# A change to a kernel

A Trainium2 kernel in raw Bass. Each change is traced through the code before it is run; then its result is given, and at the end why.

## The inputs

The reference program's inputs, by name, type and shape:

~~~text
x: float32 [4, 512, 128]
ctx_1024: float32 [4, 154, 128]
mask_BxSxS2_bk1: bool [4, 512, 154]
L0_ffn_w1: float32 [512, 128]
L0_ffn_conv_w: float32 [512, 1, 3]
L0_ffn_conv_b: float32 [512]
L0_ffn_w2: float32 [128, 512]
L1_xattn_Wq: float32 [128, 128]
L1_xattn_bq: float32 [128]
L1_xattn_Wk: float32 [128, 128]
L1_xattn_bk: float32 [128]
L1_xattn_Wv: float32 [128, 128]
L1_xattn_bv: float32 [128]
L1_xattn_Wo: float32 [128, 128]
L1_xattn_bo: float32 [128]
L1_ffn_centroids: float32 [8, 128]
L1_ffn_Wp: float32 [128, 128]
L1_ffn_bp: float32 [128]
L1_ffn_W1: float32 [8, 128, 512]
L1_ffn_b1: float32 [8, 512]
L1_ffn_W2: float32 [8, 512, 128]
L1_ffn_b2: float32 [8, 128]
~~~

## The kernel

This version passes the check below. Parts that the changes do not touch are left out, as marked.

~~~python
from contextlib import ExitStack
import numpy as np
import concourse.bass as bass
from concourse import mybir
F32 = mybir.dt.float32
F16 = mybir.dt.float16
U8 = mybir.dt.uint8
U32 = mybir.dt.uint32
ALU = mybir.AluOpType
ACT = mybir.ActivationFunctionType
AX_X = mybir.AxisListType.X
P = 128
BATCH, SEQ, D = 4, 512, 128
KEYS = 154
HEADS, HD = 16, 8
GROUPS, PER_GROUP = 4, 4
TILES = SEQ // P
REST = KEYS - P
QUAD = 32
HIDDEN = 512
CH = HIDDEN // P
EXPERTS = 8
ROUND = 12582912.0
# ... lines 24 to 48 stand in the diff
    def at(self, b, k):
        return b * self.per + (k + self.first)
def build(nc, x, ctxt, ctx_km, mask_tm, mask_t, w1t, conv_w, conv_b, w2t, wq_t, bq, wk_t, bk, bk_col, wv_t, bv,
          wo_t, bo, cent, wp, bp_col, moe_w1, moe_b1, moe_w2, moe_b2, ident_in, blocks_in, iota_in, out):
    with ExitStack() as ctx:
        def sb(name, shape, dt=F32):
            return ctx.enter_context(nc.sbuf_tensor(name, shape, dt))
        def sem(name):
            return ctx.enter_context(nc.semaphore(name))
        def sig(name, per, first=0):
            return Signal(sem(name), per, first)
        ident = sb("ident", [P, P])
        ident16 = sb("ident16", [P, P], F16)
        mask_diag = sb("mask_diag", [P, P], F16)
# ... lines 63 to 70 stand in the diff
        w_mean = sb("w_mean", [P, 2])
# ... lines 72 to 78 left out
        wp_s = sb("wp_s", [P, D])
# ... lines 80 to 83 left out
        bp_s = sb("bp_s", [P, 1])
# ... lines 85 to 87 left out
        cent_t = sb("cent_t", [P, EXPERTS])
        cent_t_sq = sb("cent_t_sq", [P, EXPERTS])
        c_norm = sb("c_norm", [P, EXPERTS])
        c_rest = sb("c_rest", [P, EXPERTS])
# ... lines 92 to 95 left out
        eb2 = sb("eb2", [EXPERTS, D])
# ... lines 97 to 113 left out
        q_hi = sb("q_hi", [P, TILES, D], F16)
# ... lines 115 to 121 stand in the diff
        attn_t = sb("attn_t", [P, SEQ])
        gate = sb("gate", [P, 1])
# ... lines 124 to 128 left out
        xn = sb("xn", [P, TILES, D])
        xn_t = sb("xn_t", [P, SEQ])
# ... lines 131 to 133 left out
        x3 = sb("x3", [P, TILES, D])
        y_sum = sb("y_sum", [P, TILES, D])
# ... lines 136 to 140 left out
        xq_t = sb("xq_t", [P, SEQ], F16)
# ... lines 142 to 148 stand in the diff
        hq_t = sb("hq_t", [P, TILES, CH, P], F16)
        x_hi = sb("x_hi", [P, SEQ], F16)
        x_lo = sb("x_lo", [P, SEQ], F16)
        z_t = sb("z_t", [P, SEQ])
        z_sq = sb("z_sq", [P, SEQ])
        u = sb("u", [P, TILES, EXPERTS])
        r1 = sb("r1", [P, 8, TILES])
        r8 = sb("r8", [P, 8, TILES, EXPERTS])
        best = sb("best", [P, TILES, 8])
        best_i = sb("best_i", [P, TILES, 8], U32)
        best_f = sb("best_f", [P, TILES, 8])
        comb = sb("comb", [P, TILES, EXPERTS])
        comb_t = sb("comb_t", [EXPERTS, SEQ])
        hidden = sb("hidden", [P, 2, CH, SEQ])
        ew1_raw = hidden[:].rearrange("p r c t -> p (r c t)")
        ps = ctx.enter_context(nc.psum_tensor("ps", [P, 8 * 512], F32))
        def bank(i, n=1):
            return ps[:, 512 * i:512 * (i + n)]
# ... lines 167 to 169 left out
        s_bit_w = sem("s_bitnet_weights_loaded")
# ... lines 171 to 173 left out
        s_exp_rest = sem("s_expert_rest_loaded")
# ... lines 175 to 184 left out
        s_ew1_lo = sem("s_expert_w1_low")
# ... lines 186 to 192 stand in the diff
        v_ready = [sig(f"values_ready{l}", 5) for l in range(2)]
# ... lines 194 to 200 left out
        ln_out = [sig(f"ln_out{n}", TILES) for n in range(4)]
# ... lines 202 to 208 left out
        shift = [sig(f"shift_features{l}", 2 * TILES) for l in range(2)]
# ... lines 210 to 213 left out
        pv = [sig(f"weighted_values{l}", GROUPS) for l in range(2)]
# ... lines 215 to 217 left out
        x1_out = sig("x1_ready", 1)
# ... lines 219 to 245 left out
        x3_out = sig("x3_ready", 1)
        xn2_tr = sig("xn_transposed2", 1)
        xn2_out = sig("xn_t_ready2", 2)
        xlo_out = sig("x_lo_ready", 1)
# ... lines 250 to 255 stand in the diff
        b2_mm = sig("expert_bias_product", 1)
# ... lines 257 to 259 left out
        y_used = sig("expert_output_added", 1 + TILES * EXPERTS)
        def wait(eng, signal, b, k):
            eng.wait_ge(signal.sem, signal.at(b, k))
# ... lines 263 to 268 stand in the diff
                sp.dma_start(ctx_k[:], ctx_km[b]).then_inc(ctx_loaded.sem, 16)
# ... lines 270 to 286 stand in the diff
                nc.gpsimd.memset(t[:].rearrange("p a b -> p (a b)").bitcast(F32), 0.0).then_inc(s_pool_set, 1)
            nc.gpsimd.memset(kv_bias[:], 0.0).then_inc(s_bias_set, 1)
            pool.dma_start(ident[:], ident_in).then_inc(s_const, 16)
# ... lines 290 to 329 left out
        def _(act):
# ... lines 331 to 333 left out
            act.dma_start(bo_s[:], bo.partition_broadcast(P)).then_inc(s_proj_w, 16)
# ... lines 335 to 340 stand in the diff
                        e, c = divmod(n, CH)
                        wait(act, h_mm, m, n + 1)
                        if e >= 2:
                            wait(act, y_mm, m, e - 1)
                        nc.scalar.activation(hidden[:, e % 2, c], bank(5), ACT.Gelu, bias=eb1[:, n:n + 1],
                                             scale=1.0 / W1_SCALE).then_inc(gelu.sem, 1)
            def turn(b, experts):
                def experts_at(point, part=slice(None)):
                    if experts:
                        gelus(b - 1, EXPERT_SPANS[point][part])
# ... lines 351 to 368 left out
                def attention(l):
                    wait(act, q_split[l], b, 1)
                    for part in (slice(0, HD), slice(2 * HD, 3 * HD)):
                        nc.scalar.activation(q_feat[:, :, :, part], q_hi[:].rearrange("p t (h d) -> p t h d", d=HD),
                                             ACT.Copy).then_inc(q_hi2[l].sem, 1)
                    wait(act, qh_t[l], b, 1)
                    nc.scalar.activation(q_hi_t[:], bank16(4)[:, 0:SEQ], ACT.Copy).then_inc(qh_out[l].sem, 1)
                    def q_operand(t):
                        wait(act, qf_t[l], b, t + 1)
# ... lines 378 to 396 stand in the diff
                wait(act, ctx_loaded, b, 32)
                act.wait_ge(s_memset, 7)
                values(0, ctx_k[:])
                k_operands(0)
# ... lines 401 to 409 stand in the diff
                experts_at("quant")
                wait(act, xq_tr, b, 1)
                nc.scalar.activation(xq_t[:], bank16(0)[:, 0:SEQ], ACT.Copy).then_inc(xqt_out.sem, 1)
# ... lines 413 to 425 left out
                for t in range(TILES):
                    wait(act, hq_tr, b, t + 1)
                    nc.scalar.activation(hq_t[:, t].rearrange("p c k -> p (c k)"), bank16(4)[:, 0:HIDDEN],
                                         ACT.Copy).then_inc(hqt_out.sem, 1)
                experts_at("norm2")
                wait(act, kv_out, b, 1)
# ... lines 432 to 458 stand in the diff
                then(nc.vector.tensor_scalar(root.bitcast(I32), a.bitcast(I32), 1, None, ALU.logical_shift_right))
                then(nc.vector.tensor_scalar(root.bitcast(I32), root.bitcast(I32), -1, RSQRT_GUESS, ALU.mult, ALU.add))
                for _ in range(NEWTON):
                    then(nc.vector.tensor_tensor(t, root, root, ALU.mult))
                    then(nc.vector.scalar_tensor_tensor(out=t, in0=t, scalar=-0.5, in1=a, op0=ALU.mult, op1=ALU.mult))
                    then(nc.vector.scalar_tensor_tensor(out=root, in0=t, scalar=1.5, in1=root, op0=ALU.add,
                                                        op1=ALU.mult))
# ... lines 466 to 486 left out
# ... lines 487 to 495 stand in the diff
                                    ALU.max).then_inc(s_bit, 1)
            dve.wait_ge(s_bit, 3)
            nc.vector.reciprocal(w_scale[:], w_mean[:]).then_inc(s_bit, 1)
# ... lines 499 to 507 stand in the diff
                dve.wait_ge(s_bit, done + 2)
                nc.vector.tensor_scalar(bit, raw, -1.0, None, ALU.max).then_inc(s_bit, 1)
# ... lines 510 to 530 left out
            next_centroid_step(nc.vector.tensor_scalar(c_norm[:], bank(2)[:, 0:EXPERTS], 0.99, None, ALU.min))
# ... lines 532 to 537 stand in the diff
                    for t in range(TILES):
                        wait(dve, y_used, m, 1 if e == 0 else 1 + TILES * (e - 1) + t + 1)
                        nc.vector.scalar_tensor_tensor(out=y_sum[:, t], in0=bank(6 + e % 2)[:, t * D:(t + 1) * D],
                                                       scalar=comb[:, t, e:e + 1], in1=y_sum[:, t], op0=ALU.mult,
                                                       op1=ALU.add).then_inc(y_used.sem, 1)
# ... lines 543 to 551 stand in the diff
                    nc.vector.memset(gate[:], 0.0)
                    for t in range(TILES):
                        nc.vector.bn_aggr(mean_var[:, t], moments[:, t]).then_inc(ln_mom[n].sem, 1)
                    wait(dve, ln_mom[n], b, 2 * TILES)
                    count = [0]
                    def then(instruction):
                        count[0] += 1
                        instruction.then_inc(ln_rstd[n].sem, 1)
                        wait(dve, ln_rstd[n], b, count[0])
                    then(nc.vector.tensor_scalar(newton[:, 0], mean_var[:, :, 1], LN_EPS, shrink, ALU.add, ALU.mult))
                    inverse_root(then, newton[:, 0], rstd[:], newton[:, 1])
                    assert count[0] == LN_STEPS
                    for t in range(TILES):
                        nc.vector.tensor_scalar(dst[:, t], src[:, t], mean_var[:, t, 0:1], rstd[:, t:t + 1],
                                                ALU.subtract, ALU.mult).then_inc(ln_out[n].sem, 1)
                    wait(dve, ln_out[n], b, TILES)
                def split_q(l):
                    nc.vector.tensor_copy(q_hi[:], q_f[:]).then_inc(q_split[l].sem, 1)
                    wait(dve, q_split[l], b, 1)
# ... lines 571 to 577 stand in the diff
                            (h0, n), _ = MAX_HEADS[2 * p], MAX_HEADS[2 * p + 1]
# ... lines 579 to 584 left out
                        nc.vector.tensor_copy(q_feat[:, t, :, 3 * HD], neg_max[:, t]).then_inc(shift[l].sem, 1)
# ... lines 586 to 598 stand in the diff
                    o = bank(0, 4).rearrange("p (s f) -> p s f", f=QUAD)
                    nc.vector.reciprocal(denom[:], o[:, :, HD]).then_inc(attn_out[l].sem, 1)
# ... lines 601 to 605 left out
# ... lines 606 to 619 stand in the diff
# ... lines 620 to 622 left out
                nc.vector.reciprocal(a_scale[:], top[:]).then_inc(xq_scale.sem, 1)
# ... lines 624 to 629 left out
                nc.vector.reciprocal(a_step[:], a_scale[:]).then_inc(xq_scale.sem, 1)
                wait(dve, xq_out, b, TILES)
                nc.vector.tensor_scalar(xq[:], x_whole[:], ROUND, None, ALU.subtract).then_inc(xq_out.sem, 1)
                wait(dve, xq_scale, b, 5)
# ... lines 634 to 639 stand in the diff
                    nc.vector.tensor_tensor(h_pad[:, c, 1:SEQ + 1], bank(c), step_row[:],
# ... lines 641 to 686 left out
                nc.vector.scalar_tensor_tensor(out=q_f[:], in0=bank(0).rearrange("p (t d) -> p t d", t=TILES),
                                               scalar=HD ** -0.5, in1=bq_s[:].unsqueeze(1).broadcast_to([P, TILES, D]),
# ... lines 689 to 772 stand in the diff
            pe.wait_ge(s_memset, 7)
            pe.wait_ge(s_bit, 2)
            nc.tensor.matmul(bank(0)[:, 0:2], ones[:], abs_sums[:], start=True, stop=True).then_inc(s_wsum, 1)
            pe.wait_ge(s_cent, CENTROID_STEPS - 5)
            nc.tensor.transpose(bank(1)[:, 0:EXPERTS], cent_s[:], ident[0:EXPERTS, 0:EXPERTS]).then_inc(s_cent_pe, 1)
            pe.wait_ge(s_cent, CENTROID_STEPS - 3)
# ... lines 779 to 784 stand in the diff
                        wait(pe, xlo_out, m, 1)
                        pe.wait_ge(s_ew1_lo, 1)
                        pe.wait_ge(s_exp_rest, 48)
# ... lines 788 to 808 left out
            def turn(b, experts):
                def experts_at(point):
                    if experts:
                        expert_steps(b - 1, EXPERT_SPANS[point])
# ... lines 813 to 832 left out
                def weighted_values(l, g):
# ... lines 834 to 838 left out
                    for c in range(2):
                        for j in range(PER_GROUP):
# ... lines 841 to 847 stand in the diff
                    wait(pe, q_split[l], b, 1)
                    for t in range(TILES):
                        mm = nc.tensor.transpose(bank16(4)[:, t * P:(t + 1) * P], q_hi[:, t], ident16[:])
# ... lines 851 to 855 left out
                    def feature_transposes(t):
                        wait(pe, shift[l], b, 2 * t + 2)
                        if t == 0:
                            wait(pe, q_hi2[l], b, 2)
                            wait(pe, q_split[l], b, 2)
                        if t >= 1:
                            wait(pe, q_out[l], b, t)
                        for g in range(GROUPS):
                            mm = nc.tensor.transpose(bank16(4)[:, g * P:(g + 1) * P],
                                                     q_feat[:, t, 4 * g:4 * g + 4, :].rearrange("p h f -> p (h f)"),
                                                     ident16[:])
                        mm.then_inc(qf_t[l].sem, 1)
                    for t in range(TILES):
                        for p in range(3):
# ... lines 870 to 872 left out
                            for s in range(2):
                                h0, n = MAX_HEADS[2 * p + s]
                                dst = bank(2 * (m % 2) + s)[:, 0:n * KEYS]
                                mm = nc.tensor.matmul(dst, q_hi_t[:, t * P:(t + 1) * P],
                                                      k_blocks[l][:, h0:h0 + n, :].rearrange("p h k -> p (h k)"),
                                                      start=True, stop=(l == 1))
                                if l == 0:
                                    mm = nc.tensor.matmul(dst.rearrange("p (h k) -> p h k", k=KEYS), mask_diag[:],
# ... lines 881 to 896 stand in the diff
                        weighted_values(l, g)
                    wait(pe, o_out[l], b, GROUPS)
                    for t in range(TILES):
                        for g in range(GROUPS):
# ... lines 901 to 928 stand in the diff
                nc.tensor.matmul(bank(4), ones[:], step_diag[:].rearrange("p t k -> p (t k)"), start=True,
# ... lines 930 to 965 left out
                transposed(bank(4), xn).then_inc(xn1_tr.sem, 1)
                wait(pe, xn1_out, b, 1)
                for t in range(TILES):
# ... lines 969 to 975 stand in the diff
                for t in range(TILES):
                    mm = nc.tensor.matmul(bank(0)[:, t * D:(t + 1) * D], attn_t[:, t * P:(t + 1) * P], wo_s[:],
# ... lines 978 to 1009 stand in the diff
# ... lines 1010 to 1050 left out
~~~

## The check

Each version is built for the chip and then run in the instruction-level simulator with its race detector on. The run must end, and the outputs must be finite and agree with the reference within bounds. A version can fail by a data race, a semaphore race, a deadlock, NaN or inf, wrong values, a read of memory that it has not written, or a refusal by the build. The simulator fills memory that was never written with NaN and refuses most reads of bytes that still belong to an earlier tile.

## Change 1, to the kernel above

~~~diff
--- before.py
+++ after.py
@@ -24,25 +24,28 @@
 W1_SCALE = 256.0
 MASKED = -10000.0
 LN_EPS = 1e-5
+RING = 16
 PAIRS = (CH + 1) * GROUPS // 2
 I32 = mybir.dt.int32
 RSQRT_GUESS = 1597463007
 NEWTON = 3
 LN_STEPS = 3 + 3 * NEWTON
 CENTROID_STEPS = 11 + 3 * NEWTON
-ROUTE_STEPS = 38 + 2 * (2 + 3 * NEWTON)
+DISTANCE_STEPS = 17 + 2 + 3 * NEWTON
+RANK_STEPS = DISTANCE_STEPS + 2 + 3 * NEWTON + 2 + 2 * TILES
+ROUTE_STEPS = RANK_STEPS + 10
 MAX_HEADS = ((0, 3), (3, 3), (6, 3), (9, 3), (12, 2), (14, 2))
-EXPERT_STEPS = {"keys": 3, "max0_0": 1, "max0_1": 1, "max0_2": 1, "shift0": 1, "quant": 7, "conv": 5, "hq": 3,
-                "norm2": 4, "max1_0": 1, "max1_1": 1, "max1_2": 1, "shift1": 1, "norm3": 6}
+EXPERT_STEPS = {"keys": 3, "max0_0": 1, "max0_1": 1, "max0_2": 1, "max0_3": 1, "quant": 7, "conv": 4, "hq": 4,
+                "norm2": 4, "query1": 2, "max1_0": 1, "max1_1": 1, "max1_2": 1, "max1_3": 1, "out1": 1, "norm3": 3}
 LAST_STEP = EXPERTS * CH + TILES
 assert sum(EXPERT_STEPS.values()) == LAST_STEP
 EXPERT_SPANS = {}
 for _name, _n in EXPERT_STEPS.items():
     _at = sum(len(_r) for _r in EXPERT_SPANS.values())
     EXPERT_SPANS[_name] = range(_at, _at + _n)
-EXPERT_SPANS["all"] = range(LAST_STEP)
-def experts_due(end):
-    return EXPERTS if end == LAST_STEP else max(0, -(-(end - 3 * TILES) // TILES))
+EXPERT_ADDS = {name: range(e, e + 1) for e, name in
+               enumerate(("quant", "steps", "conv", "hq", "norm2", "shift1", "exp1", "norm3"))}
+LATE = 12
 class Signal:
     def __init__(self, sem, per, first=0):
         self.sem, self.per, self.first = sem, per, first
@@ -63,8 +66,6 @@
         ones = sb("ones", [P, P])
         head_blocks = sb("head_blocks", [P, HEADS])
         iota8 = sb("iota8", [P, EXPERTS])
-        w1_raw = sb("w1_raw", [P, HIDDEN])
-        w2_raw = sb("w2_raw", [P, CH, D])
         bit_w1 = sb("bit_w1", [P, HIDDEN], F16)
         bit_w2 = sb("bit_w2", [P, CH, D], F16)
         abs_sums = sb("abs_sums", [P, 2])
@@ -115,7 +116,9 @@
         q_hi_t = sb("q_hi_t", [P, SEQ], F16)
         q_op = sb("q_op", [P, GROUPS, SEQ], F16)
         neg_max = sb("neg_max", [P, TILES, HEADS])
-        probs = sb("probs", [P, 10, SEQ])
+        probs = sb("probs", [P, RING, SEQ])
+        w1_raw = probs[:, 0, :]
+        w2_raw = probs[:, 1, :].rearrange("p (c d) -> p c d", c=CH)
         o_t = sb("o_t", [P, GROUPS, SEQ])
         denom = sb("denom", [P, TILES * HEADS])
         attn = sb("attn", [P, TILES, D])
@@ -142,7 +145,7 @@
         step_diag = sb("step_diag", [P, TILES, P])
         step_row = sb("step_row", [P, SEQ])
         h_pad = sb("h_pad", [P, CH, SEQ + 2])
-        h_conv = sb("h_conv", [P, CH, SEQ])
+        h_conv = probs[:, CH:2 * CH, :]
         h_tanh = probs[:, 0:CH, :]
         h_whole = o_t
         hq = sb("hq", [P, TILES, HIDDEN], F16)
@@ -186,7 +189,7 @@
         x_loaded = sig("x_loaded", 16)
         ctx_loaded = sig("ctx_loaded", 32)
         mask_loaded = sig("mask_loaded", 32)
-        stored = sig("stored", 16)
+        stored = sig("stored", 16, 16)
         masks = sig("masks_converted", 2)
         kb_ready = [sig(f"k_blocks_ready{l}", 1) for l in range(2)]
         kf_ready = [sig(f"k_features_ready{l}", 3) for l in range(2)]
@@ -250,6 +253,7 @@
         z_mm = sig("z_product", 1)
         z_out = sig("z_ready", 2)
         dots = sig("centroid_dots", 1)
+        dots_out = sig("centroid_dots_copied", 2)
         route = sig("routing_steps", ROUTE_STEPS)
         comb_tr = sig("comb_transposed", 1)
         combt_out = sig("comb_t_ready", 1)
@@ -263,6 +267,7 @@
         block = ctx.enter_context(nc.Block())
         @block.sync
         def _(sp):
+            sp.sem_inc(stored.sem, 16)
             def load_batch(b):
                 sp.dma_start(x_in[:], x[b].rearrange("(t p) d -> p t d", p=P)).then_inc(x_loaded.sem, 16)
                 sp.dma_start(ctx_t[:], ctxt[b]).then_inc(ctx_loaded.sem, 16)
@@ -270,17 +275,27 @@
                 sp.dma_start(m_tok8[:], mask_tm[b].rearrange("(t p) k -> p t k", p=P)).then_inc(mask_loaded.sem, 16)
                 sp.dma_start(m_key8[:], mask_t[b]).then_inc(mask_loaded.sem, 16)
             load_batch(0)
-            sp.dma_start(w1_raw[:], w1t).then_inc(s_bit_w, 16)
-            sp.dma_start(w2_raw[:], w2t.rearrange("(c p) d -> p c d", p=P)).then_inc(s_bit_w, 16)
+            sp.dma_start(w1_raw, w1t).then_inc(s_bit_w, 16)
+            sp.dma_start(w2_raw, w2t.rearrange("(c p) d -> p c d", p=P)).then_inc(s_bit_w, 16)
             sp.dma_start(cw[:], conv_w.rearrange("(c p) k -> p c k", p=P)).then_inc(s_bit_w, 16)
             sp.dma_start(cb[:], conv_b).then_inc(s_bit_w, 16)
             sp.dma_start(ew1_raw.rearrange("p (e f) -> p e f", e=EXPERTS), moe_w1.rearrange("e d f -> d e f")).then_inc(s_exp_w1, 16)
             sp.dma_start(ew2[:], moe_w2.rearrange("e (c p) d -> p e c d", p=P)).then_inc(s_exp_rest, 16)
             sp.dma_start(eb1[:], moe_b1).then_inc(s_exp_rest, 16)
             sp.dma_start(eb2[:], moe_b2).then_inc(s_exp_rest, 16)
-            with sp.Fori(1, BATCH) as b:
-                wait(sp, pv[1], b - 1, GROUPS)
+            def load_next(b):
+                wait(sp, x1_out, b - 1, 1)
                 load_batch(b)
+            def store(m):
+                wait(sp, y_used, m, 1 + TILES * EXPERTS)
+                sp.dma_start(out[m].rearrange("(t p) d -> p t d", p=P), y_sum[:]).then_inc(stored.sem, 16)
+            load_next(1)
+            with sp.Fori(2, BATCH) as b:
+                load_next(b)
+                store(b - 2)
+            store(BATCH - 2)
+            store(BATCH - 1)
+            sp.wait_ge(stored.sem, 16 * (BATCH + 1))
         @block.gpsimd
         def _(pool):
             for n, t in enumerate([*k_main, *k_rest]):
@@ -335,6 +350,16 @@
             act.dma_start(wp_s[:], wp).then_inc(s_proj_w, 16)
             act.dma_start(bp_s[:], bp_col).then_inc(s_proj_w, 16)
             act.dma_start(cent_s[:], cent).then_inc(s_proj_w, 16)
+            def routing_operands(m):
+                wait(act, xn2_tr, m, 1)
+                nc.scalar.activation(x_hi[:], bank(2), ACT.Copy).then_inc(xn2_out.sem, 1)
+                nc.scalar.activation(xn_t[:], bank(2), ACT.Copy).then_inc(xn2_out.sem, 1)
+                wait(act, z_mm, m, 1)
+                nc.scalar.activation(z_t[:], bank(3), ACT.Identity, bias=bp_s[:, 0:1]).then_inc(z_out.sem, 1)
+                nc.scalar.activation(z_sq[:], bank(3), ACT.Square, bias=bp_s[:, 0:1]).then_inc(z_out.sem, 1)
+            def weights_by_expert(m):
+                wait(act, comb_tr, m, 1)
+                nc.scalar.activation(comb_t[:], bank(4)[0:EXPERTS, :], ACT.Copy).then_inc(combt_out.sem, 1)
             def gelus(m, steps):
                 for n in steps:
                     if n < EXPERTS * CH:
@@ -378,19 +403,16 @@
                         nc.scalar.activation(q_op[:, :, t * P:(t + 1) * P],
                                              bank16(4)[:, 0:SEQ].rearrange("p (g k) -> p g k", g=GROUPS),
                                              ACT.Copy).then_inc(q_out[l].sem, 1)
-                    experts_at(f"max{l}_0")
-                    for t in range(TILES - 1):
+                    for t in range(TILES):
+                        experts_at(f"max{l}_{t}")
                         if t >= 1:
-                            experts_at(f"max{l}_{t}")
-                        q_operand(t)
-                    experts_at(f"shift{l}")
+                            q_operand(t - 1)
                     q_operand(TILES - 1)
                     for k in range(PAIRS):
                         wait(act, s_key[l], b, k + 1)
-                        last = (2 * k + 1 - 10) // 5
-                        if 2 * k + 1 >= 10:
-                            wait(act, pv[l], b, last + 1)
-                        slot = 2 * k % 10
+                        if 2 * k + 1 >= RING:
+                            wait(act, pv[l], b, (2 * k + 1 - RING) // 5 + 1)
+                        slot = 2 * k % RING
                         nc.scalar.activation(probs[:, slot:slot + 2, :],
                                              bank(2 * (k % 2), 2).rearrange("p (c t) -> p c t", c=2),
                                              ACT.Exp).then_inc(exped[l].sem, 1)
@@ -401,9 +423,13 @@
                 wait(act, kv_mm, b, 1)
                 nc.scalar.activation(k1_t[:], bank(1)[:, 0:KEYS], ACT.Identity,
                                      bias=bk_s[:, 0:1]).then_inc(k1t_out.sem, 1)
+                if experts:
+                    routing_operands(b - 1)
                 experts_at("keys")
                 attention(0)
-                if not experts:
+                if experts:
+                    weights_by_expert(b - 1)
+                else:
                     act.wait_ge(s_exp_w1, 16)
                     nc.scalar.activation(ew1_hi[:].rearrange("p e f -> p (e f)"), ew1_raw, ACT.Copy,
                                          scale=W1_SCALE).then_inc(s_ew1, 1)
@@ -432,27 +458,19 @@
                 values(1, kv1[:, :, D:2 * D])
                 wait(act, xn1_tr, b, 1)
                 nc.scalar.activation(xn_t[:], bank(4), ACT.Copy).then_inc(xn1_out.sem, 1)
+                experts_at("query1")
                 attention(1)
+                experts_at("out1")
                 wait(act, a_tr, b, 1)
                 nc.scalar.activation(attn_t[:], bank(4), ACT.Copy).then_inc(at_out.sem, 1)
                 experts_at("norm3")
-                wait(act, xn2_tr, b, 1)
-                nc.scalar.activation(x_hi[:], bank(4), ACT.Copy).then_inc(xn2_out.sem, 1)
-                nc.scalar.activation(xn_t[:], bank(4), ACT.Copy).then_inc(xn2_out.sem, 1)
-                wait(act, z_mm, b, 1)
-                nc.scalar.activation(z_t[:], bank(1), ACT.Identity, bias=bp_s[:, 0:1]).then_inc(z_out.sem, 1)
-                nc.scalar.activation(z_sq[:], bank(1), ACT.Square, bias=bp_s[:, 0:1]).then_inc(z_out.sem, 1)
-                if experts:
-                    store(b - 1)
-            def store(m):
-                wait(act, y_used, m, 1 + TILES * EXPERTS)
-                act.dma_start(out[m].rearrange("(t p) d -> p t d", p=P), y_sum[:]).then_inc(stored.sem, 16)
             turn(0, False)
             with act.Fori(1, BATCH) as b:
                 turn(b, True)
-            gelus(BATCH - 1, range(LAST_STEP))
-            store(BATCH - 1)
-            act.wait_ge(stored.sem, 16 * BATCH)
+            routing_operands(BATCH - 1)
+            gelus(BATCH - 1, range(LATE))
+            weights_by_expert(BATCH - 1)
+            gelus(BATCH - 1, range(LATE, LAST_STEP))
         @block.vector
         def _(dve):
             def inverse_root(then, a, root, t):
@@ -487,9 +505,9 @@
             nc.vector.tensor_copy(ident16[:], ident[:]).then_inc(s_ident, 1)
             nc.vector.tensor_scalar(mask_diag[:], ident[:], MASKED, None, ALU.mult).then_inc(s_ident, 1)
             dve.wait_ge(s_bit_w, 64)
-            nc.vector.tensor_reduce(abs_sums[:, 0:1], w1_raw[:], AX_X, ALU.add,
+            nc.vector.tensor_reduce(abs_sums[:, 0:1], w1_raw, AX_X, ALU.add,
                                     apply_absolute_value=True).then_inc(s_bit, 1)
-            nc.vector.tensor_reduce(abs_sums[:, 1:2], w2_raw[:].rearrange("p c d -> p (c d)"), AX_X, ALU.add,
+            nc.vector.tensor_reduce(abs_sums[:, 1:2], probs[:, 1, :], AX_X, ALU.add,
                                     apply_absolute_value=True).then_inc(s_bit, 1)
             dve.wait_ge(s_wsum, 1)
             nc.vector.tensor_scalar(w_mean[:], bank(0)[:, 0:2], 1.0 / (HIDDEN * D), 1e-5, ALU.mult,
@@ -499,9 +517,7 @@
             dve.wait_ge(s_bit, 4)
             nc.vector.reciprocal(w_step[:], w_scale[:]).then_inc(s_bit, 1)
             done = 5
-            for n, (raw, bit) in enumerate(((w1_raw[:], bit_w1[:]),
-                                            (w2_raw[:].rearrange("p c d -> p (c d)"),
-                                             bit_w2[:].rearrange("p c d -> p (c d)")))):
+            for n, (raw, bit) in enumerate(((w1_raw, bit_w1[:]), (probs[:, 1, :], bit_w2[:].rearrange("p c d -> p (c d)")))):
                 nc.vector.tensor_scalar(raw, raw, w_scale[:, n:n + 1], ROUND, ALU.mult, ALU.add).then_inc(s_bit, 1)
                 dve.wait_ge(s_bit, done + 1)
                 nc.vector.tensor_scalar(raw, raw, ROUND, 1.0, ALU.subtract, ALU.min).then_inc(s_bit, 1)
@@ -532,6 +548,84 @@
             next_centroid_step(nc.vector.tensor_scalar(c_rest[:], c_norm[:], -1.0, 1.0, ALU.mult, ALU.add))
             next_centroid_step(nc.vector.tensor_scalar(bq_s[:], bq_s[:], HD ** -0.5, None, ALU.mult))
             assert done[0] == CENTROID_STEPS, done
+            def spread(a):
+                return a.unsqueeze(2).broadcast_to([P, TILES, EXPERTS])
+            def all_tokens(a):
+                return a.unsqueeze(1).broadcast_to([P, TILES, EXPERTS])
+            def copy_dots(m):
+                wait(dve, xn2_out, m, 2)
+                nc.vector.tensor_tensor(x_lo[:], xn_t[:], x_hi[:], ALU.subtract).then_inc(xlo_out.sem, 1)
+                wait(dve, dots, m, 1)
+                per_token = bank(2)[:, 0:16 * TILES].rearrange("p (t f) -> p t f", f=16)
+                nc.vector.tensor_copy(r8[:, 7], per_token[:, :, 0:EXPERTS]).then_inc(dots_out.sem, 1)
+                nc.vector.tensor_copy(r1[:, 0], per_token[:, :, EXPERTS]).then_inc(dots_out.sem, 1)
+                wait(dve, dots_out, m, 2)
+            def stepper(m, first):
+                step = [first]
+                def then(instruction):
+                    step[0] += 1
+                    instruction.then_inc(route.sem, 1)
+                    wait(dve, route, m, step[0])
+                return step, then
+            def route_distances(m):
+                step, then = stepper(m, 0)
+                then(nc.vector.tensor_scalar(r1[:, 1], r1[:, 0], 1e-14, None, ALU.max))
+                inverse_root(then, r1[:, 1], r1[:, 2], r1[:, 5])
+                then(nc.vector.tensor_scalar(r1[:, 2], r1[:, 2], 0.95, 1.0, ALU.mult, ALU.min))
+                then(nc.vector.tensor_tensor(r1[:, 3], r1[:, 0], r1[:, 2], ALU.mult))
+                then(nc.vector.tensor_tensor(r1[:, 3], r1[:, 3], r1[:, 2], ALU.mult))
+                then(nc.vector.tensor_scalar(r1[:, 3], r1[:, 3], 0.99, None, ALU.min))
+                then(nc.vector.tensor_scalar(r1[:, 4], r1[:, 3], -1.0, 1.0, ALU.mult, ALU.add))
+                then(nc.vector.tensor_tensor(r8[:, 0], r8[:, 7], spread(r1[:, 2]), ALU.mult))
+                then(nc.vector.tensor_tensor(r8[:, 1], all_tokens(c_norm[:]), spread(r1[:, 3]), ALU.add))
+                then(nc.vector.scalar_tensor_tensor(out=r8[:, 1], in0=r8[:, 0], scalar=-2.0, in1=r8[:, 1],
+                                                    op0=ALU.mult, op1=ALU.add))
+                then(nc.vector.tensor_scalar(r8[:, 1], r8[:, 1], 0.0, 2.0, ALU.max, ALU.mult))
+                then(nc.vector.tensor_tensor(r8[:, 2], all_tokens(c_rest[:]), spread(r1[:, 4]), ALU.mult))
+                then(nc.vector.tensor_scalar(r8[:, 2], r8[:, 2], 1e-7, None, ALU.add))
+                then(nc.vector.reciprocal(r8[:, 2], r8[:, 2]))
+                then(nc.vector.tensor_tensor(r8[:, 3], r8[:, 1], r8[:, 2], ALU.mult))
+                then(nc.vector.tensor_scalar(r8[:, 3], r8[:, 3], 1.0, 1.0 + 1e-7, ALU.add, ALU.max))
+                then(nc.vector.tensor_scalar(r8[:, 6], r8[:, 3], 1.0, None, ALU.add))
+                then(nc.vector.scalar_tensor_tensor(out=r8[:, 4], in0=r8[:, 3], scalar=-1.0, in1=r8[:, 6],
+                                                    op0=ALU.add, op1=ALU.mult))
+                assert step[0] == DISTANCE_STEPS, step[0]
+            def route_ranks(m):
+                step, then = stepper(m, DISTANCE_STEPS)
+                inverse_root(then, r8[:, 4], r8[:, 5], r8[:, 6])
+                then(nc.vector.tensor_tensor(r8[:, 5], r8[:, 5], r8[:, 4], ALU.mult))
+                then(nc.vector.scalar_tensor_tensor(out=u[:], in0=r8[:, 5], scalar=-1.0, in1=r8[:, 3],
+                                                    op0=ALU.mult, op1=ALU.subtract))
+                nc.vector.memset(gate[:], 0.0)
+                for t in range(TILES):
+                    nc.vector.max(best[:, t], u[:, t]).then_inc(route.sem, 1)
+                step[0] += TILES
+                wait(dve, route, m, step[0])
+                nc.vector.memset(gate[:], 0.0)
+                for t in range(TILES):
+                    nc.vector.max_index(best_i[:, t], best[:, t], u[:, t]).then_inc(route.sem, 1)
+                step[0] += TILES
+                wait(dve, route, m, step[0])
+                assert step[0] == RANK_STEPS, step[0]
+            def route_weights(m):
+                step, then = stepper(m, RANK_STEPS)
+                then(nc.vector.tensor_copy(best_f[:], best_i[:]))
+                then(nc.vector.tensor_tensor(r1[:, 5], best[:, :, 0], best[:, :, 1], ALU.add))
+                then(nc.vector.reciprocal(r1[:, 5], r1[:, 5]))
+                then(nc.vector.tensor_tensor(r1[:, 6], best[:, :, 1], r1[:, 5], ALU.mult))
+                then(nc.vector.tensor_tensor(r1[:, 7], best[:, :, 0], r1[:, 5], ALU.mult))
+                for n in range(2):
+                    target = comb[:] if n == 0 else r8[:, 6]
+                    then(nc.vector.tensor_tensor(target, all_tokens(iota8[:]), spread(best_f[:, :, n]),
+                                                 ALU.is_equal))
+                    then(nc.vector.tensor_tensor(target, target, spread(r1[:, 6 + n]), ALU.mult))
+                then(nc.vector.tensor_tensor(comb[:], comb[:], r8[:, 6], ALU.add))
+                assert step[0] == ROUTE_STEPS, step[0]
+            def start_sum(m):
+                wait(dve, b2_mm, m, 1)
+                wait(dve, stored, m, 0)
+                nc.vector.tensor_tensor(y_sum[:], bank(4).rearrange("p (t d) -> p t d", t=TILES), x3[:],
+                                        ALU.add).then_inc(y_used.sem, 1)
             def expert_adds(m, experts_range):
                 for e in experts_range:
                     wait(dve, y_mm, m, e + 1)
@@ -543,9 +637,8 @@
             def turn(b, experts):
                 def experts_at(point):
                     if experts:
-                        span = EXPERT_SPANS[point]
-                        expert_adds(b - 1, range(experts_due(span.start), experts_due(span.stop)))
-                def layernorm(n, src, dst, shrink=1.0, meanwhile=None):
+                        expert_adds(b - 1, EXPERT_ADDS[point])
+                def layernorm(n, src, dst, shrink=1.0):
                     for t in range(TILES):
                         nc.vector.bn_stats(moments[:, t], src[:, t]).then_inc(ln_mom[n].sem, 1)
                     wait(dve, ln_mom[n], b, TILES)
@@ -571,7 +664,7 @@
                     nc.vector.tensor_tensor(q_feat[:, :, :, HD:2 * HD], q_f[:].rearrange("p t (h d) -> p t h d", d=HD),
                                             q_hi[:].rearrange("p t (h d) -> p t h d", d=HD),
                                             ALU.subtract).then_inc(q_split[l].sem, 1)
-                def attention(l):
+                def attention(l, meanwhile):
                     for t in range(TILES):
                         for p in range(3):
                             m = 3 * t + p
@@ -586,13 +679,14 @@
                         wait(dve, shift[l], b, 2 * t + 1)
                         nc.vector.tensor_tensor(q_feat[:, t, :, 3 * HD + 1], neg_max[:, t], q_feat[:, t, :, 3 * HD],
                                                 ALU.subtract).then_inc(shift[l].sem, 1)
-                        experts_at(f"max{l}_{t}" if t < TILES - 1 else f"shift{l}")
                     if l == 1 and not experts:
                         dve.wait_ge(s_ew1, 1)
                         nc.vector.scalar_tensor_tensor(out=ew1_lo[:].rearrange("p e f -> p (e f)"), in0=ew1_raw,
                                                        scalar=W1_SCALE, in1=ew1_hi[:].rearrange("p e f -> p (e f)"),
                                                        op0=ALU.mult, op1=ALU.subtract).then_inc(s_ew1_lo, 1)
                     for g in range(GROUPS):
+                        if experts:
+                            meanwhile[g]()
                         wait(dve, pv[l], b, g + 1)
                         nc.vector.tensor_copy(o_t[:, g], bank(4)).then_inc(o_out[l].sem, 1)
                     wait(dve, o_tok[l], b, 1)
@@ -606,14 +700,18 @@
                 wait(dve, x_loaded, b, 16)
                 layernorm(0, x_in, q_f, shrink=float(HD))
                 split_q(0)
+                if experts:
+                    copy_dots(b - 1)
                 wait(dve, kv_mm, b, 1)
                 nc.vector.tensor_tensor(kv1[:].rearrange("p c n -> p (c n)"), bank(0), kv_bias[:].rearrange(
                     "p c n -> p (c n)"), ALU.add).then_inc(kv_out.sem, 1)
-                experts_at("keys")
-                attention(0)
+                attention(0, [lambda: route_distances(b - 1), lambda: route_ranks(b - 1),
+                              lambda: route_weights(b - 1), lambda: None])
                 nc.vector.tensor_tensor(x1[:], x_in[:], attn[:], ALU.add).then_inc(x1_out.sem, 1)
                 wait(dve, x1_out, b, 1)
                 layernorm(1, x1, xn)
+                if experts:
+                    start_sum(b - 1)
                 experts_at("quant")
                 nc.vector.tensor_reduce(top[:], xn[:], AX_X, ALU.max,
                                         apply_absolute_value=True).then_inc(xq_scale.sem, 1)
@@ -634,6 +732,7 @@
                 for t in range(TILES):
                     nc.vector.tensor_scalar(step_diag[:, t], ident[:], a_step[:, t:t + 1], w_step[:, 0:1], ALU.mult,
                                             ALU.mult).then_inc(diag_out.sem, 1)
+                experts_at("steps")
                 wait(dve, step_out, b, 1)
                 for c in range(CH):
                     wait(dve, up, b, c + 1)
@@ -689,84 +788,22 @@
                                                op0=ALU.mult, op1=ALU.add).then_inc(q_ready.sem, 1)
                 wait(dve, q_ready, b, 1)
                 split_q(1)
-                attention(1)
+                attention(1, [lambda: experts_at("shift1"), lambda: None, lambda: experts_at("exp1"), lambda: None])
                 wait(dve, o_mm, b, 1)
                 wait(dve, x2b_out, b, 1)
                 nc.vector.tensor_tensor(x3[:], bank(0).rearrange("p (t d) -> p t d", t=TILES), x2_bo[:],
                                         ALU.add).then_inc(x3_out.sem, 1)
                 wait(dve, x3_out, b, 1)
+                layernorm(3, x3, xn)
                 experts_at("norm3")
-                layernorm(3, x3, xn)
-                wait(dve, xn2_out, b, 2)
-                nc.vector.tensor_tensor(x_lo[:], xn_t[:], x_hi[:], ALU.subtract).then_inc(xlo_out.sem, 1)
-                wait(dve, dots, b, 1)
-                step = [0]
-                def then(instruction):
-                    step[0] += 1
-                    instruction.then_inc(route.sem, 1)
-                    wait(dve, route, b, step[0])
-                per_token = bank(2)[:, 0:16 * TILES].rearrange("p (t f) -> p t f", f=16)
-                def spread(a):
-                    return a.unsqueeze(2).broadcast_to([P, TILES, EXPERTS])
-                def all_tokens(a):
-                    return a.unsqueeze(1).broadcast_to([P, TILES, EXPERTS])
-                then(nc.vector.tensor_copy(r1[:, 0], per_token[:, :, EXPERTS]))
-                then(nc.vector.tensor_scalar(r1[:, 1], r1[:, 0], 1e-14, None, ALU.max))
-                inverse_root(then, r1[:, 1], r1[:, 2], r1[:, 5])
-                then(nc.vector.tensor_scalar(r1[:, 2], r1[:, 2], 0.95, 1.0, ALU.mult, ALU.min))
-                then(nc.vector.tensor_tensor(r1[:, 3], r1[:, 0], r1[:, 2], ALU.mult))
-                then(nc.vector.tensor_tensor(r1[:, 3], r1[:, 3], r1[:, 2], ALU.mult))
-                then(nc.vector.tensor_scalar(r1[:, 3], r1[:, 3], 0.99, None, ALU.min))
-                then(nc.vector.tensor_scalar(r1[:, 4], r1[:, 3], -1.0, 1.0, ALU.mult, ALU.add))
-                then(nc.vector.tensor_tensor(r8[:, 0], per_token[:, :, 0:EXPERTS], spread(r1[:, 2]), ALU.mult))
-                then(nc.vector.tensor_tensor(r8[:, 1], all_tokens(c_norm[:]), spread(r1[:, 3]), ALU.add))
-                then(nc.vector.scalar_tensor_tensor(out=r8[:, 1], in0=r8[:, 0], scalar=-2.0, in1=r8[:, 1],
-                                                    op0=ALU.mult, op1=ALU.add))
-                then(nc.vector.tensor_scalar(r8[:, 1], r8[:, 1], 0.0, 2.0, ALU.max, ALU.mult))
-                then(nc.vector.tensor_tensor(r8[:, 2], all_tokens(c_rest[:]), spread(r1[:, 4]), ALU.mult))
-                then(nc.vector.tensor_scalar(r8[:, 2], r8[:, 2], 1e-7, None, ALU.add))
-                then(nc.vector.reciprocal(r8[:, 2], r8[:, 2]))
-                then(nc.vector.tensor_tensor(r8[:, 3], r8[:, 1], r8[:, 2], ALU.mult))
-                then(nc.vector.tensor_scalar(r8[:, 3], r8[:, 3], 1.0, 1.0 + 1e-7, ALU.add, ALU.max))
-                then(nc.vector.tensor_scalar(r8[:, 6], r8[:, 3], 1.0, None, ALU.add))
-                then(nc.vector.scalar_tensor_tensor(out=r8[:, 4], in0=r8[:, 3], scalar=-1.0, in1=r8[:, 6],
-                                                    op0=ALU.add, op1=ALU.mult))
-                inverse_root(then, r8[:, 4], r8[:, 5], r8[:, 6])
-                then(nc.vector.tensor_tensor(r8[:, 5], r8[:, 5], r8[:, 4], ALU.mult))
-                then(nc.vector.scalar_tensor_tensor(out=u[:], in0=r8[:, 5], scalar=-1.0, in1=r8[:, 3],
-                                                    op0=ALU.mult, op1=ALU.subtract))
-                nc.vector.memset(gate[:], 0.0)
-                for t in range(TILES):
-                    nc.vector.max(best[:, t], u[:, t]).then_inc(route.sem, 1)
-                step[0] += TILES
-                wait(dve, route, b, step[0])
-                nc.vector.memset(gate[:], 0.0)
-                for t in range(TILES):
-                    nc.vector.max_index(best_i[:, t], best[:, t], u[:, t]).then_inc(route.sem, 1)
-                step[0] += TILES
-                wait(dve, route, b, step[0])
-                then(nc.vector.tensor_copy(best_f[:], best_i[:]))
-                then(nc.vector.tensor_tensor(r1[:, 5], best[:, :, 0], best[:, :, 1], ALU.add))
-                then(nc.vector.reciprocal(r1[:, 5], r1[:, 5]))
-                then(nc.vector.tensor_tensor(r1[:, 6], best[:, :, 1], r1[:, 5], ALU.mult))
-                then(nc.vector.tensor_tensor(r1[:, 7], best[:, :, 0], r1[:, 5], ALU.mult))
-                for n in range(2):
-                    target = comb[:] if n == 0 else r8[:, 6]
-                    then(nc.vector.tensor_tensor(target, all_tokens(iota8[:]), spread(best_f[:, :, n]),
-                                                 ALU.is_equal))
-                    then(nc.vector.tensor_tensor(target, target, spread(r1[:, 6 + n]), ALU.mult))
-                then(nc.vector.tensor_tensor(comb[:], comb[:], r8[:, 6], ALU.add))
-                assert step[0] == ROUTE_STEPS, step[0]
-                wait(dve, comb_tr, b, 1)
-                nc.vector.tensor_copy(comb_t[:], bank(3)[0:EXPERTS, :]).then_inc(combt_out.sem, 1)
-                wait(dve, b2_mm, b, 1)
-                if experts:
-                    wait(dve, stored, b, 0)
-                nc.vector.tensor_tensor(y_sum[:], bank(0).rearrange("p (t d) -> p t d", t=TILES), x3[:],
-                                        ALU.add).then_inc(y_used.sem, 1)
             turn(0, False)
             with dve.Fori(1, BATCH) as b:
                 turn(b, True)
+            copy_dots(BATCH - 1)
+            route_distances(BATCH - 1)
+            route_ranks(BATCH - 1)
+            route_weights(BATCH - 1)
+            start_sum(BATCH - 1)
             expert_adds(BATCH - 1, range(EXPERTS))
         @block.tensor
         def _(pe):
@@ -779,6 +816,35 @@
             nc.tensor.matmul(bank(2)[:, 0:EXPERTS], ones[:], cent_t_sq[:], start=True, stop=True).then_inc(s_cent_pe, 1)
             pe.wait_ge(s_ident, 2)
             pe.wait_ge(s_cent, CENTROID_STEPS)
+            def transposed(dst, src):
+                for t in range(TILES):
+                    mm = nc.tensor.transpose(dst[:, t * P:(t + 1) * P], src[:, t],
+                                             ident[:] if dst.dtype == F32 else ident16[:])
+                return mm
+            def routing_products(m):
+                wait(pe, ln_out[3], m, TILES)
+                transposed(bank(2), xn).then_inc(xn2_tr.sem, 1)
+                wait(pe, xn2_out, m, 2)
+                nc.tensor.matmul(bank(3), wp_s[:], xn_t[:], start=True, stop=True).then_inc(z_mm.sem, 1)
+                wait(pe, z_out, m, 2)
+                for t in range(TILES):
+                    tokens = slice(t * P, (t + 1) * P)
+                    nc.tensor.matmul(bank(2)[:, 16 * t:16 * t + EXPERTS], z_t[:, tokens], cent_t[:], start=True,
+                                     stop=True)
+                    mm = nc.tensor.matmul(bank(2)[:, 16 * t + EXPERTS:16 * t + EXPERTS + 1], z_sq[:, tokens],
+                                          ones[:, 0:1], start=True, stop=True)
+                mm.then_inc(dots.sem, 1)
+            def bias_products(m):
+                wait(pe, route, m, ROUTE_STEPS)
+                pe.wait_ge(s_exp_rest, 48)
+                for t in range(TILES):
+                    mm = nc.tensor.transpose(bank(4)[0:EXPERTS, t * P:(t + 1) * P], comb[:, t], ident[:])
+                mm.then_inc(comb_tr.sem, 1)
+                wait(pe, combt_out, m, 1)
+                for t in range(TILES):
+                    mm = nc.tensor.matmul(bank(4)[:, t * D:(t + 1) * D], comb_t[:, t * P:(t + 1) * P], eb2[:],
+                                          start=True, stop=True)
+                mm.then_inc(b2_mm.sem, 1)
             def expert_steps(m, steps):
                 for n in steps:
                     if n == 0:
@@ -841,7 +907,7 @@
                             quad = slice(QUAD * j, QUAD * (j + 1))
                             n = 5 * g + (j if c == 0 else 4)
                             mm = nc.tensor.matmul(bank(4)[quad, :], (v_rest if c else v_main)[l][:, 4 * g + j, :],
-                                                  probs[:, n % 10, :], start=(c == 0), stop=(c == 1),
+                                                  probs[:, n % RING, :], start=(c == 0), stop=(c == 1),
                                                   tile_position=(0, QUAD * j))
                     mm.then_inc(pv[l].sem, 1)
                 def attention(l):
@@ -881,16 +947,17 @@
                                                           m_tok[:, t].unsqueeze(1).broadcast_to([P, n, KEYS]),
                                                           start=False, stop=True)
                             mm.then_inc(s_tok[l].sem, 1)
-                        if t >= 1:
-                            feature_transposes(t - 1)
-                        experts_at(f"max{l}_{t}" if t < TILES - 1 else f"shift{l}")
+                            if p == 0:
+                                experts_at(f"max{l}_{t}")
+                            if p == 1 and t >= 1:
+                                feature_transposes(t - 1)
                     feature_transposes(TILES - 1)
                     wait(pe, q_out[l], b, TILES)
                     wait(pe, k_ready[l], b, 2 * PER_GROUP)
                     if l == 0:
                         wait(pe, masks, b, 2)
                     k = 0
-                    for g, ahead in enumerate((5, 7, 9, 10)):
+                    for g, ahead in enumerate((5, 8, 10, 10)):
                         while k < ahead:
                             score_pair(l, k)
                             k += 1
@@ -901,28 +968,31 @@
                             mm = nc.tensor.transpose(bank(t)[:, g * P:(g + 1) * P], o_t[:, g, t * P:(t + 1) * P],
                                                      ident[:])
                     mm.then_inc(o_tok[l].sem, 1)
-                def transposed(dst, src):
-                    for t in range(TILES):
-                        mm = nc.tensor.transpose(dst[:, t * P:(t + 1) * P], src[:, t],
-                                                 ident[:] if dst.dtype == F32 else ident16[:])
-                    return mm
                 key_features(0)
                 wait(pe, ctx_loaded, b, 32)
                 pe.wait_ge(s_proj_w, 16 * 7)
                 pe.wait_ge(s_kv_w, 16 * 13)
                 if experts:
-                    wait(pe, y_used, b - 1, 1)
+                    wait(pe, x3_out, b - 1, 1)
                 for c in range(2):
                     nc.tensor.matmul(bank(0)[:, c * 2 * D:(c + 1) * 2 * D], ctx_t[:, c * KEYS:c * KEYS + P], wkv_s[:],
                                      start=True, stop=True)
                 nc.tensor.matmul(bank(1)[:, 0:KEYS], wkv_s[:, 0:D], ctx_t[:, 0:KEYS], start=True,
                                  stop=True).then_inc(kv_mm.sem, 1)
+                if experts:
+                    routing_products(b - 1)
                 experts_at("keys")
+                if experts:
+                    wait(pe, dots_out, b - 1, 2)
                 wait(pe, k_ready[0], b, 2 * PER_GROUP)
                 wait(pe, kv_out, b, 1)
                 wait(pe, k1t_out, b, 1)
                 attention(0)
+                if experts:
+                    bias_products(b - 1)
                 experts_at("quant")
+                if experts:
+                    wait(pe, y_used, b - 1, 1)
                 wait(pe, xq_out, b, TILES + 1)
                 transposed(bank16(0), xq).then_inc(xq_tr.sem, 1)
                 wait(pe, diag_out, b, TILES)
@@ -969,7 +1039,9 @@
                     mm = nc.tensor.matmul(bank(0)[:, t * D:(t + 1) * D], xn_t[:, t * P:(t + 1) * P], wq_s[:],
                                           start=True, stop=True)
                 mm.then_inc(q_mm.sem, 1)
+                experts_at("query1")
                 attention(1)
+                experts_at("out1")
                 wait(pe, attn_out[1], b, 2)
                 transposed(bank(4), attn).then_inc(a_tr.sem, 1)
                 wait(pe, at_out, b, 1)
@@ -978,32 +1050,13 @@
                                           start=True, stop=True)
                 mm.then_inc(o_mm.sem, 1)
                 experts_at("norm3")
-                wait(pe, ln_out[3], b, TILES)
-                transposed(bank(4), xn).then_inc(xn2_tr.sem, 1)
-                wait(pe, xn2_out, b, 2)
-                nc.tensor.matmul(bank(1), wp_s[:], xn_t[:], start=True, stop=True).then_inc(z_mm.sem, 1)
-                wait(pe, z_out, b, 2)
-                for t in range(TILES):
-                    tokens = slice(t * P, (t + 1) * P)
-                    nc.tensor.matmul(bank(2)[:, 16 * t:16 * t + EXPERTS], z_t[:, tokens], cent_t[:], start=True,
-                                     stop=True)
-                    mm = nc.tensor.matmul(bank(2)[:, 16 * t + EXPERTS:16 * t + EXPERTS + 1], z_sq[:, tokens],
-                                          ones[:, 0:1], start=True, stop=True)
-                mm.then_inc(dots.sem, 1)
-                wait(pe, route, b, ROUTE_STEPS)
-                pe.wait_ge(s_exp_rest, 48)
-                for t in range(TILES):
-                    mm = nc.tensor.transpose(bank(3)[0:EXPERTS, t * P:(t + 1) * P], comb[:, t], ident[:])
-                mm.then_inc(comb_tr.sem, 1)
-                wait(pe, combt_out, b, 1)
-                for t in range(TILES):
-                    mm = nc.tensor.matmul(bank(0)[:, t * D:(t + 1) * D], comb_t[:, t * P:(t + 1) * P],
-                                          eb2[:], start=True, stop=True)
-                mm.then_inc(b2_mm.sem, 1)
             turn(0, False)
             with pe.Fori(1, BATCH) as b:
                 turn(b, True)
-            expert_steps(BATCH - 1, range(LAST_STEP))
+            routing_products(BATCH - 1)
+            expert_steps(BATCH - 1, range(LATE))
+            bias_products(BATCH - 1)
+            expert_steps(BATCH - 1, range(LATE, LAST_STEP))
 def kernel(x, ctx_1024, mask_BxSxS2_bk1, L0_ffn_w1, L0_ffn_conv_w, L0_ffn_conv_b, L0_ffn_w2, L1_xattn_Wq, L1_xattn_bq,
            L1_xattn_Wk, L1_xattn_bk, L1_xattn_Wv, L1_xattn_bv, L1_xattn_Wo, L1_xattn_bo, L1_ffn_centroids, L1_ffn_Wp,
            L1_ffn_bp, L1_ffn_W1, L1_ffn_b1, L1_ffn_W2, L1_ffn_b2):
~~~

### Trace

1. The diff in order.
   - Constants: `RING = 16`; DISTANCE, RANK and ROUTE step counts; a new `EXPERT_STEPS`; `EXPERT_ADDS`; `LATE = 12`.
   - SBUF: `w1_raw`, `w2_raw` and `h_conv` become views of `probs`, now 16 slots.
   - Semaphores: `stored` starts at 16; `dots_out` is new.
   - Sync: it loads after `x1_out` and now also stores.
   - Scalar: `routing_operands` moves into the next turn, and so does the copy in `weights_by_expert`, which was Vector's before; the ring waits change.
   - Vector: routing is split and run between pv copies of the next turn; expert adds move.
   - Tensor: routing uses banks 2 and 3, the bias product uses bank 4, and both move to the next turn; score look-ahead is 5, 8, 10, 10.

2. Space. `probs` grows by 6 slots of 2048 bytes, 12288 bytes. Removed are `w1_raw` 2048, `w2_raw` 2048 and `h_conv` 8192, also 12288. The net change is zero.

3. Step counts.
   - `EXPERT_STEPS` is 3+4+7+4+4+4+2+4+1+3 = 36, and `LAST_STEP` is 32+4 = 36.
   - Distances: 1 + 11 + 16 = 28 = 17+2+9.
   - Ranks: 28 + 11 + 2 + 4 + 4 = 49.
   - Weights: 5 + 4 + 1 = 10, so 59. The old 60 contained the copy into `r1[:, 0]`, which now counts on `dots_out`.
   - `r8[:, 7]` is in bounds, and the routing steps otherwise use 0 to 6.

4. Do the aliases clash? DMA fills slots 0 and 1 at setup, and Vector works on them after `dve.wait_ge(s_bit_w, 64)`. The first Exp into them follows `q_split[0]`, issued later by Vector's FIFO queue. `h_conv` takes slots 4 to 7 and `h_tanh` 0 to 3, so they are disjoint. FFN use lies between the two attentions; `o_out[0]` at 4 means all pv reads are done, and the layer-1 scores depend on the FFN result through `xn` and `q_f`.

5. The ring. Pair k=0 writes slots 0,1; k=7 writes 14,15; k=8 writes 0,1 after pv ≥ (17-16)//5+1 = 1; k=9 writes 2,3 after pv ≥ 1. Group 0 reads n=0..4, covering all four slots. Group g needs pairs to n=5g+4: g=1 needs five with eight issued, g=2 needs eight with ten, g=3 needs ten. Pairs 8 and 9 are issued after pv group 1, so Scalar's wait for group 0 can be met.

6. Stores. `sp.sem_inc(stored.sem, 16)` gives 16. `wait(dve, stored, m, 0)` asks 16(m+1): 16 for m=0, 32 for m=1 after store 0, 64 for m=3 after store 2. The end asks 80 = 16+64. `store(m)` needs `y_used` at 33(m+1), and `start_sum(m+1)` needs that store, so increments are serial. Can Sync stall? At b=2 it loads after `x1_out(1)`, then stores 0 after turn 1. At b=3 `x1_out(2)` comes before Vector's `start_sum(1)`. No cycle appears.

7. Early loads. Is `x_in` still read at `x1_out`? The add itself carries that increment. `ctx_t` was read by the kv product, and the masks were converted before the layer-0 scores (`wait(pe, masks, b, 2)`). Layer 1 takes `kv1` and `k1_t`. The Pool lines are left out.

8. Routing in turn b for m=b-1. Tensor waits `ln_out[3]`, transposes `xn` to bank 2, waits both `xn2_out`, writes bank 3, waits both `z_out`, then puts the dots in bank 2. Earlier readers of banks 1 to 3 finished by `attn_out[1]`; bank 0's reader is covered by `wait(pe, x3_out, b - 1, 1)`. Attention reuses bank 2 only after `wait(pe, dots_out, b - 1, 2)`. Scalar serves routing after `k1t_out`, which needs `kv_mm`, issued earlier. Vector is in `copy_dots` before `kv_out`; Tensor needs `kv_out` only later. The waits can all be met.

9. Lifetimes. `xn` is rewritten by `layernorm(1)`, after `dots` was awaited. `xn_t` is rewritten by Scalar after `xn1_tr`; `xlo_out` and `z_mm` precede. `x3` lasts to `start_sum(b-1)`, ahead of its next write. `comb` is rewritten after the previous batch's e=7 adds on the same queue, with Vector's waits on its own later `route` increments between.

10. Bank 4. `bias_products` starts after `wait(pe, o_out[l], b, GROUPS)`. Scalar copies the transposed weights, `combt_out` is awaited, then the same bank is written. `start_sum` reads it, and `wait(pe, y_used, b - 1, 1)` stands before the `step_diag` product into bank 4.

11. That y_used wait used to open the turn; did it guard banks 6 and 7? The expert-product lines are left out. The pacing kept from before (`hidden` reuse, 36 steps) suggests expert e's product at steps 4e+4 to 4e+7. Bank 6's last add, e=6, is at `exp1`, before `x3_out`. Bank 7's, e=7, is at `norm3`, after `ln_out[3]`. Step 0 waits `xlo_out`, whose subtract follows those adds on Vector, and step 8 falls in `quant`, after the whole routing chain. The Trainium skill's VectorE queue is strict FIFO, so the order holds through that chain.

12. Expert adds against products.
    - `quant`, steps 7 to 13: step 12 reuses bank 6 and needs e=0, added in `quant` after `start_sum`. `LATE = 12` fits in the tail.
    - `steps` adds e=1, product complete at step 11.
    - `conv` adds e=2, needing step 15 of 14..17; step 16 needs e=1, already added.
    - `hq` adds e=3, needing step 19 of 18..21.
    - `norm2` adds e=4, needing step 23 of 22..25.
    - `shift1` adds e=5, needing step 27 in `query1`, before attention.
    - `exp1` adds e=6, needing step 31 in `max1_3`; step 32 needs e=5.
    - `norm3` adds e=7, step 35.
    The exact positions of `conv`, `hq` and `norm2` on Tensor and Vector are left out, so a cycle there cannot be tested.

13. Scalar against Tensor in the max phase. Tensor runs `max_t` at p=0, then `feature_transposes(t-1)` at p=1; Scalar runs `max_t`, then `q_operand(t-1)`. The transpose for t=1 waits `q_out` ≥ 1, produced by Scalar in iteration 1. `query1` and `out1` stand in matching places on both engines.

14. Tail. Tensor: routing, steps 0 to 11, bias, 12 to 35. Scalar follows the same order. Vector runs the full routing and `start_sum`, whose bias product Tensor issues after steps 0 to 11, then the adds. It terminates.

15. Weighing. No printed line fails. The riskiest new access is the early product into bank 7, closed by the `xlo_out` wait at step 0 behind the in-order e=7 adds. What remains is a deadlock possibility at the unseen `conv` and `hq` points. The forecast is a pass.

Verdict before the run: it passes the check (chance of passing: 77 in 100).

### Result

The version passed the check.

## Why change 1 passed

A near version failed with a data race:

~~~text
PsumBankConflict: PSUM bank conflict (core 0): DVE READ(ps) and the earlier PE WRITE(ps) both use PSUM bank 0, partitions 0-31, and nothing orders them: the earlier instruction is PE instruction #373 and engine DVE is only synchronized with PE instructions through #363.
Prior Instruction I-2858 :  PE Matmult out=[dt.float32@ps_set+256:[[4096, 128], [1, 256]]] in=[dt.float32@wkv_s_set:[[256, 128], [1, 256]], dt.float32@ctx_t_set+154:[[282, 128], [1, 128]]] start_tensor_calc=True stop_tensor_calc=True tile_size=(128, 128) tile_position=(0, 0) 
[cut]
~~~

From that version to this one:

~~~diff
--- before.py
+++ after.py
@@ -973,4 +973,6 @@
                 pe.wait_ge(s_proj_w, 16 * 7)
                 pe.wait_ge(s_kv_w, 16 * 13)
+                if experts:
+                    wait(pe, x3_out, b - 1, 1)
                 for c in range(2):
                     nc.tensor.matmul(bank(0)[:, c * 2 * D:(c + 1) * 2 * D], ctx_t[:, c * KEYS:c * KEYS + P], wkv_s[:],
~~~

The easiest place to break was PSUM bank 0 at the turn boundary. Turn b-1 ends with Vector reading it in `nc.vector.tensor_tensor(x3[:], bank(0)...`. Turn b opens with Tensor writing it in `nc.tensor.matmul(bank(0)[:, c * 2 * D:(c + 1) * 2 * D], ctx_t...`. The earlier kernel kept them apart with `wait(pe, y_used, b - 1, 1)` at the same spot, and with `wait(pe, ln_out[3], b, TILES)` before turn b-1's routing products. The change moves routing after the kv product and the `y_used` wait down past `quant`. Without a replacement, Tensor can pass from `o_mm` to the kv product.

The near version lacked only `wait(pe, x3_out, b - 1, 1)`. Its message names the prior Tensor write: `wkv_s` against `ctx_t` at offset 154 into `ps` offset 256, which is c=1. The Vector read is given only as `READ(ps)` in bank 0; likely it is the x3 add. The added line waits on the increment of that add, so its read has finished.

The rule is in the message and in the Trainium skill's PSUM page: two engines may not use one bank and quadrant at once unless ordered. The simulator pass says nothing about the chip, which was not run.

The trace in hindsight. The forecast was right. Step 8 decided it with "bank 0's reader is covered by `wait(pe, x3_out, b - 1, 1)`", the line the near version lacked. Recounting gives 36 expert steps, 28, 49 and 59 routing steps, 12288 bytes on each side, and 16, 32, 64 and 80 for `stored`. Step 15 called bank 7 the riskiest access, while the run shown breaks on bank 0. Step 11's and step 12's product pacing (4e+4 to 4e+7) was inferred around left-out lines, and step 7 left the Pool lines open. The pass settles for the simulator step 12's open doubt about a deadlock at `conv`, `hq` and `norm2`.

To carry over. When a wait at the top of a loop turn is moved later because the work it named moved, list each PSUM bank the turn's first products write and check that its last reader in the previous turn is still awaited before them.
